# A change to a kernel

A Trainium2 kernel in raw Bass. Each change is traced through the code before it is run; then its result is given, and at the end why.

## The inputs

From the reference program:

~~~python
kernel_name = 'mk_audio_tower_d1_tok_audfeat768_r4_43c7cb'
~~~

The reference program's inputs, by name, type and shape:

~~~text
x: float32 [64, 256, 192]
L0_tok_gamma: float32 [192]
L0_tok_beta: float32 [192]
L0_tok_w: float32 [192]
L0_tok_b: float32 [1]
L0_attn_w_key: float32 [512, 192]
L0_attn_w_value: float32 [512, 192]
L0_attn_w_query: float32 [512, 192]
L0_attn_w_gate: float32 [8, 192]
L0_attn_w_out: float32 [192, 512]
L0_ffn_gate_w: float32 [192, 16]
L0_ffn_gate_b: float32 [16]
L0_ffn_bias: float32 [16]
L0_ffn_Wu: float32 [16, 192, 128]
L0_ffn_bu: float32 [16, 128]
L0_ffn_Wg: float32 [16, 192, 128]
L0_ffn_bg: float32 [16, 128]
L0_ffn_Wd: float32 [16, 128, 192]
L0_ffn_bd: float32 [16, 192]
L0_ffn_sWu: float32 [192, 128]
L0_ffn_sbu: float32 [128]
L0_ffn_sWg: float32 [192, 128]
L0_ffn_sbg: float32 [128]
L0_ffn_sWd: float32 [128, 192]
L0_ffn_sbd: float32 [192]
~~~

## The kernel

This version passes the check below. Parts that the changes do not touch are left out, as marked.

~~~python
from contextlib import ExitStack
import concourse.bass as bass
from concourse import mybir
B, N, D = 64, 256, 192
KEEP = int(N * 0.7)
STEPS = KEEP + KEEP % 2
TILES = STEPS // 2
TPC = 5
CHUNKS = TILES // TPC
CS = 2 * TPC
NH, DK = 8, 64
E, G, HID = 16, 8, 128
TOP = 4
SCALE = 2.5
EPS = 1e-5
DECAY, WRITE = 0.95, 0.1
HD = D // 2
R = CS * NH
CT = TPC * 128
HT = CT // 2
ROUNDS = (STEPS + 7) // 8
# ... lines 22 to 27 stand in the diff
BT2 = BLK // 128
ROOM = TOK + BLK
BLOCKS = (TOK * TOP - E) // BLK + E
BLOCKS += -BLOCKS % 4
ROWLEN = D + 2 * E
SKIP = 1.0e7
AHEAD = 4
WAW = 2 * 2 * HID
def tower(nc, a, out):
# ... lines 37 to 39 left out
    with es:
        sb = lambda name, shape, dt=f32: es.enter_context(nc.sbuf_tensor(name, shape, dt))
# ... lines 42 to 44 left out
        ident = sb("ident", [128, 128])
        wall = sb("wall", [128, E * WAW])
        wa = wall[0:HD, :]
        wd = sb("wd", [HID, E * D])
        swu = sb("swu", [HD, 2, HID])
        swg = sb("swg", [HD, 2, HID])
        swd = sb("swd", [HID, D])
        bu = sb("bu", [HID, E + 1])
        bg = sb("bg", [HID, E + 1])
        bd = sb("bd", [E + 1, D])
        tok4 = sb("tok4", [128, TILES])
        rank = sb("rank", [128, TOP])
        earlier = sb("earlier", [128, 128], bf16)
        earlier_in = sb("earlier_in", [128, 128])
        ones = sb("ones", [128, 128], bf16)
        carry = sb("carry", [128, E])
        base = sb("base", [128, E])
        blki = sb("blki", [1, BLOCKS])
        pad = sb("pad", [128, BT2, ROWLEN])
        epsc = sb("epsc", [128, 1])
        gw = sb("gw", [HD, 2, E])
        gb = sb("gb", [E, 1])
        rb = sb("rb", [128, E])
        iota = sb("iota", [128, E])
        causal = sb("causal", [R, CS])
        tdecay = sb("tdecay", [128, TPC])
        kv = sb("kv", [128, 4 * STEPS * NH])
        AT = kv[0:HD, 0:2 * STEPS * NH].rearrange("p (c n) -> p c n", c=2)
        BT = kv[0:HD, 2 * STEPS * NH:4 * STEPS * NH].rearrange("p (c n) -> p c n", c=2)
        W = sb("W", [HD, 2, D])
        taken = [0]
        def in_kv(p, n):
            lo = taken[0]
            taken[0] += n
            assert taken[0] <= 4 * STEPS * NH
            return kv[0:p, lo:lo + n]
        mhalf = sb("mhalf", [128, 128])
        xin = h[:, 0:XBUF * XC * D].rearrange("p (i n) -> p i n", i=XBUF)
        xst = h[:, TILES * D - 128 * 6:TILES * D].rearrange("p (n k) -> p n k", k=6)
# ... lines 84 to 86 left out
        xtmp = in_kv(128, 128)
        xvar = in_kv(128, 128)
        xrs = in_kv(128, 128)
        gam = in_kv(128, D)
        bet = in_kv(128, D)
        tw = in_kv(128, D)
        gamw = in_kv(128, D)
        tb = sb("tb", [128, 1])
# ... lines 95 to 101 stand in the diff
        odd = sb("odd", [B, TILES], u32)
        gidx = sb("gidx", [128, TILES + 2 * TPC], u32)
        kidx = sb("kidx", [S0, 2], u32)
        kone = sb("kone", [S0, 2, 1], u32)
        spare = [XBUF * XC * D]
        def in_h(p, x, y):
            lo = spare[0]
            spare[0] += x * y
            assert spare[0] <= TILES * D - 128 * 6
            return h[0:p, lo:lo + x * y].rearrange("p (x y) -> p x y", x=x)
        wk, wq, wv, woT = (in_h(128, 4, D) for _ in range(4))
        wgt = sb("wgt", [HD, 2, NH])
# ... lines 114 to 121 left out
        wdec = sb("wdec", [HD, STEPS])
# ... lines 123 to 125 left out
        rows = [sb(f"rows{u}", [128, TPC, ROWLEN]) for u in range(2)]
# ... lines 127 to 135 left out
        P = sb("P", [R, CT])
# ... lines 137 to 165 left out
        carryi = sb("carryi", [1, E], i32)
        tabe = sb("tabe", [1, BLOCKS])
        tabr = sb("tabr", [1, BLOCKS])
        tabei = sb("tabei", [1, BLOCKS], i32)
# ... lines 170 to 172 left out
        xb = [in_kv(128, BT2 * ROWLEN).rearrange("p (t n) -> p t n", t=BT2) for u in range(4)]
        wac = [in_kv(HD, WAW) for u in range(2)]
        wdc = [in_kv(HID, D) for u in range(2)]
        xT = [in_kv(HD, 2 * BLK).rearrange("p (k n) -> p k n", k=2) for u in range(2)]
        sub = [in_kv(HID, BLK) for u in range(2)]
        acb = [in_kv(HID, BLK) for u in range(2)]
# ... lines 179 to 181 left out
        dcur = [sb(f"dcur{u}", [128, BT2], u32) for u in range(4)]
        bcur = [sb(f"bcur{u}", [128, 2]) for u in range(4)]
        YW = TPC * TOP * D
        yin = [wall[:, u * YW:(u + 1) * YW].rearrange("p (j n) -> p j n", j=TPC) for u in range(2)]
        fin = hin
        X = [pb("X0", 128, 512), pb("X1", 128, 512)]
        O = [pb("O0", 128, 512), pb("O1", 128, 512)]
# ... lines 189 to 199 stand in the diff
        per_chunk = dict(gcur_done=1, st_a=1, st_b=1, mv_a=1, mv_b=1, sd_a=1, sd_b=1, rs_a=1, rs_b=1, shift_a=1, shift_b=1, xn_a=1, xn_b=1,
                         tp_a=TPC, tp_b=TPC, xT_a=TPC, xT_b=TPC, hx_done=1, abT_done=1, ab_tp=1, ab_done=1, s_mm=2, P_done=2,
                         o_mm=3, h1_done=2, w_mm=1, W_done=1, lgT_mm=2, lgT_done=2, lg_tp=1, mx_done=1, sub_done=1, ex_done=1,
                         sum_done=1, inv_done=1, prob_done=1, sel_done=1, gs_done=1, g8_done=1, gi_done=1, ghit_done=1,
                         gm_done=1, pen_done=1, msk_done=1, e8_done=1, ei_done=1, ehit_done=1, picked_done=1, wf_done=1,
                         pos_mm=1, row_done=1, carry_done=1, prod_done=1, slots_done=1, rk_prod=1, rk_sum=1, dest_done=1,
                         wT_tp=1, wT_done=1, up_mm=2, su_done=2, ac_done=2, y_mm=3, h_done=1)
        per_block = dict(b_tp=1, b_xT=1, b_wa=1, b_wd=1, b_cur=1, b_up=1, b_su=1, b_ac=1, b_down=1, b_y=1)
        names += list(per_chunk) + list(per_block)
        s = {n: sem(n) for n in names}
        def reach(name, m, k=None):
            per = {**per_chunk, **per_block}[name]
            return per * (m + AHEAD) + (per if k is None else k)
        def wait(eng, name, m, k=None):
            eng.wait_ge(s[name], reach(name, m, k))
        def wait_reg(eng, name, m, k=None):
            wait_alone(eng, s[name], reach(name, m, k))
        def wait_alone(eng, what, count):
            register = eng.to_reg(count)
            eng.wait_ge(s["weights"], NLOAD)
# ... lines 220 to 238 left out
        def resident(c):
            return h[:, bass.ds(c * (TPC * D), TPC * D)].rearrange("p (j d) -> p j d", d=D)
# ... lines 241 to 249 left out
        SCAT = 16 * TPC * TOP
        CREDIT = SCAT // 2
        YSC = 16 * BT2
        block = es.enter_context(nc.Block())
        @block.sync
        def _(sp):
            def load(dst, src):
                sp.dma_start(dst, src).then_inc(s["weights"], 16)
                loads.append(1)
            def xload(i):
# ... lines 260 to 309 stand in the diff
            sp.dma_start(sc[:, 0, :], score_d.rearrange("(b u) n -> b (u n)", u=2)).then_inc(s["score_in"], 16)
            sp.wait_ge(s["odd_ready"], 1)
            sp.dma_start(row0_d, rowi[0:1, 0:STEPS]).then_inc(s["row0_out"], 16)
            sp.dma_start(gidx[64:128, 0:TILES], odd[:, :]).then_inc(s["odd_moved"], 16)
# ... lines 314 to 334 stand in the diff
                sp.wait_ge(s[f"ysc{r}"], YSC * (BLOCKS // 4 + 1))
            sp.wait_ge(s["b_wa"], BLOCKS + AHEAD)
            yrows = yk.rearrange("(t k) d -> t (k d)", k=TOP)
            def load_y(c, u):
                sp.dma_start(yin[u], yrows[bass.ds(c * (TPC * 128), TPC * 128), :].rearrange("(j p) n -> p j n", p=128))\
                    .then_inc(s[f"yl{u}"], 16)
            outp = out.rearrange("b t d -> b (t d)")
            def store(c, u, last=False):
                for half in range(2):
                    src = fin[u][64 * half:64 * half + 64, :, :]
                    if last and half:
                        sp.dma_start(out[:, c * CS + 1:c * CS + 2 * TPC - 2:2, :], src[:, 0:TPC - 1, :]).then_inc(s[f"st{u}"], 16)
                    else:
                        dst = outp[:, bass.ds(c * (CS * D), CS * D)].rearrange("b (j w d) -> b j w d", w=2, d=D)[:, :, half, :] \
                            if not last else out[:, c * CS:c * CS + CS - 1:2, :]
                        sp.dma_start(dst, src).then_inc(s[f"st{u}"], 16)
            load_y(0, 0)
            load_y(1, 1)
            with sp.Fori(1, CHUNKS // 2) as it:
                for u in range(2):
                    sp.wait_ge(s[f"fin_done{u}"], it)
                    load_y(2 * it + u, u)
                    store(2 * it - 2 + u, u)
            for u in range(2):
                sp.wait_ge(s[f"fin_done{u}"], CHUNKS // 2)
                store(CHUNKS - 2 + u, u, last=(u == 1))
            for u in range(2):
                sp.wait_ge(s[f"st{u}"], 32 * (CHUNKS // 2))
        NLOAD = 16 * len(loads)
        @block.gpsimd
# ... lines 365 to 373 stand in the diff
                pool.indirect_dma_start(out=x0[:, i, :], out_offset=None, in_=xrows,
                                        in_offset=bass.IndirectOffsetOnAxis(ap=kone[:, i, :], axis=0)).then_inc(s["x0_in"], 16)
            pool.wait_ge(s["x0_mv"], 1)
            nc.gpsimd.tensor_scalar(x0r[:, :], x0mv[:, :, 1], EPS, None, ALU.add).then_inc(s["x0_rstd0"], 1)
            pool.wait_ge(s["x0_rstd0"], 1)
            nc.gpsimd.tensor_tensor(x0r[:, :], x0r[:, :], mhalf[0:S0, 0:2], ALU.pow).then_inc(s["x0_rstd"], 1)
            def gather(u):
                for j in range(TPC):
                    pool.indirect_dma_start(out=hin[u][:, j, :], out_offset=None, in_=xrows,
                                            in_offset=bass.IndirectOffsetOnAxis(ap=gcur[u][:, j:j + 1], axis=0)).then_inc(s[f"gath{u}"], 16)
# ... lines 384 to 389 stand in the diff
                for k in range(TOP):
                    for j in range(TPC):
                        pool.indirect_dma_start(out=lists, out_offset=bass.IndirectOffsetOnAxis(ap=slots[u][:, j, k:k + 1], axis=0),
                                                in_=rows[u][:, j, :], in_offset=None).then_inc(s[f"scat{u}"], 16)
            for c in range(3):
# ... lines 395 to 398 left out
            with pool.Fori(0, CHUNKS // 2 - 1) as i:
                for u in range(2):
                    c = 2 * i + u
                    wait_reg(pool, "hx_done", c + 1)
                    wait_reg(pool, "gcur_done", c + 3)
                    gather(1 - u)
# ... lines 405 to 416 stand in the diff
                    for t in range(BT2):
                        pool.indirect_dma_start(out=yk, out_offset=bass.IndirectOffsetOnAxis(ap=dcur[r][:, t:t + 1], axis=0),
                                                in_=yb[r][:, t, :], in_offset=None, bounds_check=TOK * TOP - 1,
                                                oob_is_err=False).then_inc(s[f"ysc{r}"], 16)
            with pool.Fori(1, CHUNKS // 2 + 1) as it:
                for u in range(2):
                    wait_alone(pool, s[f"yl{u}"], 16 * it)
                    y4 = yin[u].rearrange("p j (k d) -> p j k d", k=TOP)
                    nc.gpsimd.tensor_tensor(y4[:, :, 2, :], y4[:, :, 2, :], y4[:, :, 3, :], ALU.add).then_inc(s[f"half_done{u}"], 1)
# ... lines 426 to 432 stand in the diff
            v.memset(pad[:, :, 0:D + E], 0.0).then_inc(s["pad_ready"], 1)
            v.memset(pad[:, :, D + E:ROWLEN], SKIP).then_inc(s["pad_ready"], 1)
            v.memset(W[:, :, :], 0.0).then_inc(s["fills"], 1)
            v.memset(picked[:, :], 0.0).then_inc(s["fills"], 1)
            v.memset(wT[:, :], 1.0).then_inc(s["fills"], 1)
            v.memset(ones[:, :], 1.0).then_inc(s["fills"], 1)
# ... lines 439 to 449 stand in the diff
                    xt = xin[:, i % XBUF, k * D:(k + 1) * D]
                    last = v.bn_stats(xst[:, i * XC + k, :], xt)
                last.then_inc(s["stats_done"], 1)
                r = slice(i * XC, (i + 1) * XC)
                dve.wait_ge(s["stats_done"], i + 1)
                v.tensor_tensor(xtmp[:, r], xst[:, r, 1], xst[:, r, 4], ALU.add).then_inc(s["mean_half"], 1)
                dve.wait_ge(s["mean_half"], i + 1)
                v.tensor_scalar(xmean[:, r], xtmp[:, r], 0.5, None, ALU.mult).then_inc(s["mean_ready"], 1)
                dve.wait_ge(s["mean_ready"], i + 1)
                for k in range(XC):
                    xt = xin[:, i % XBUF, k * D:(k + 1) * D]
                    n = i * XC + k
# ... lines 462 to 498 stand in the diff
            v.tensor_copy(gidx[0:64, 0:TILES], rowi[:, 0:STEPS:2])
            v.tensor_copy(odd[:, :], rowi[:, 1:STEPS:2]).then_inc(s["odd_ready"], 1)
            dve.wait_ge(s["kidx_in"], 16)
            v.tensor_copy(kone[:, :, 0], kidx[:, :]).then_inc(s["kone_ready"], 1)
            dve.wait_ge(s["x0_in"], 32)
# ... lines 504 to 512 left out
            for i in range(2):
                last = v.tensor_scalar(x0n[:, i, :], x0[:, i, :], x0mv[:, i, 0:1], x0r[:, i:i + 1], ALU.subtract, ALU.mult)
            last.then_inc(s["x0_norm"], 1)
            for hh in range(NH):
                dve.wait_ge(s["gate_ready"], hh + 1)
                v.tensor_tensor(gate[:, :], gate[:, :], wdec[:, :], ALU.mult).then_inc(s["bt_scaled"], 1)
                dve.wait_ge(s["bt_scaled"], 3 * hh + 1)
                dve.wait_ge(s["at_mm"], 4 * hh + 4)
                for c in range(2):
                    dst = BT[:, c, :].rearrange("p (s k) -> p s k", k=NH)[:, :, hh]
                    v.tensor_tensor(dst, (V[c])[0:HD, 0:STEPS], gate[:, :], ALU.mult).then_inc(s["bt_scaled"], 1)
            def norm(hc, n, c):
# ... lines 525 to 535 left out
                if n == "a":
                    v.tensor_scalar(rs1[:, :], rs[n][:, :], 1.0, None, ALU.add)
                v.scalar_tensor_tensor(out=shift[n][:, :], in0=mv[n][:, :, 0], scalar=-1.0, in1=rs[n][:, :], op0=ALU.mult, op1=ALU.mult)\
# ... lines 539 to 543 left out
            def mask(c):
                for k in range(2):
                    wait(dve, "s_mm", c, k + 1)
                    wait(dve, "w_mm", c - 1)
                    dst = P[:, k * HT:(k + 1) * HT].rearrange("p (t b) -> p t b", b=64)
                    v.tensor_tensor(dst, U[k][0:R, 0:HT].rearrange("p (t b) -> p t b", b=64),
                                    _bc(causal[:, k * TPC:(k + 1) * TPC], 2, 64), ALU.mult).then_inc(s["P_done"], 1)
            def attend(c, tiles):
                wait(dve, "hx_done", c)
                hc = resident(c)
                for j in tiles:
                    wait(dve, "o_mm", c, j // 2 + 1)
                    last = v.scalar_tensor_tensor(out=hc[:, j, :], in0=tile_out(ATT, j), scalar=tdecay[:, j:j + 1],
                                                  in1=hc[:, j, :], op0=ALU.mult, op1=ALU.add)
                last.then_inc(s["h1_done"], 1)
            def advance(c):
# ... lines 560 to 563 left out
                v.scalar_tensor_tensor(out=Wf, in0=Wf, scalar=DECAY ** CS, in1=O[1][0:HD, 0:2 * D],
                                       op0=ALU.mult, op1=ALU.add).then_inc(s["W_done"], 1)
            pk = picked[:, 0:TPC * E].rearrange("p (j e) -> p j e", e=E)
            def choose(i, u, meanwhile):
# ... lines 568 to 572 left out
                v.tensor_tensor(lg[:, :, :], logits, _bc(mx[:, :], 2, E), ALU.subtract).then_inc(s["sub_done"], 1)
                meanwhile()
                wait(dve, "ex_done", c)
                v.tensor_reduce(rsum[:, :], ex[:, :, :], AX.X, ALU.add).then_inc(s["sum_done"], 1)
# ... lines 577 to 579 left out
                v.tensor_tensor(prob[:, :, :], ex[:, :, :], _bc(rinv[:, :], 2, E), ALU.mult).then_inc(s["prob_done"], 1)
                wait(dve, "prob_done", c)
                v.tensor_tensor(sel[:, :, :], prob[:, :, :], _bc(rb[:, :], 1, TPC), ALU.add).then_inc(s["sel_done"], 1)
                wait(dve, "sel_done", c)
                pair = sel[:, :, :].rearrange("p j (g u) -> p j g u", u=2)
                v.tensor_tensor(gs[:, :, :], pair[:, :, :, 0], pair[:, :, :, 1], ALU.add).then_inc(s["gs_done"], 1)
# ... lines 586 to 595 left out
                for k in range(TOP):
                    last = v.tensor_tensor(hitg[:, k, :, 0:G], _bc(gi[:, :, k], 2, G), _bc(iota[:, 0:G], 1, TPC), ALU.is_equal)
                last.then_inc(s["ghit_done"], 1)
                wait(dve, "ghit_done", c)
                v.tensor_reduce(gm[:, :, :], hit[:, :, :].rearrange("p j (k g) -> p j g k", k=TOP)[:, :, 0:G, :], AX.X, ALU.add)\
                    .then_inc(s["gm_done"], 1)
                wait(dve, "gm_done", c)
                v.tensor_scalar(gm[:, :, :], gm[:, :, :], -1.0, 1.0e30, ALU.add, ALU.mult).then_inc(s["pen_done"], 1)
                wait(dve, "pen_done", c)
                for w in range(2):
                    last = v.tensor_tensor(pair[:, :, :, w], pair[:, :, :, w], gm[:, :, :], ALU.add)
# ... lines 607 to 617 left out
                for k in range(TOP):
                    last = v.tensor_tensor(hit4[:, :, :, k], _bc(gi[:, :, k], 2, E), _bc(iota[:, :], 1, TPC), ALU.is_equal)
# ... lines 620 to 623 left out
            def place(i, u):
                c = 2 * i + u
                wait(dve, "picked_done", c)
                dve.wait_ge(s[f"scat{u}"], SCAT * i + CREDIT)
                v.scalar_tensor_tensor(out=rows[u][:, :, D:D + E], in0=pk, scalar=SCALE,
                                       in1=prob[:, :, :], op0=ALU.mult, op1=ALU.mult).then_inc(s["wf_done"], 1)
# ... lines 630 to 632 left out
                v.tensor_tensor(flat, hflat, _bc(rank[:, :], 1, TPC * E), ALU.mult).then_inc(s["rk_prod"], 1)
                wait(dve, "rk_prod", c)
                v.tensor_reduce(slotrow[:, :, :].rearrange("p j e -> p (j e)"), flat, AX.X, ALU.add).then_inc(s["rk_sum"], 1)
                wait(dve, "rk_sum", c)
                v.tensor_tensor(rows[u][:, :, D + E:ROWLEN], slotrow[:, :, :], _bc(tok4[:, bass.ds(c * TPC, TPC)], 2, E), ALU.add)\
                    .then_inc(s["dest_done"], 1)
                wait(dve, "pos_mm", c)
                wait(dve, "carry_done", c - 1)
                wait(dve, "dest_done", c)
                v.tensor_tensor(slotrow[:, :, :], V[1][:, HT:HT + TPC * E].rearrange("p (j e) -> p j e", e=E),
                                _bc(carry[:, :], 1, TPC), ALU.add).then_inc(s["row_done"], 1)
                wait(dve, "row_done", c)
                v.tensor_tensor(carry[:, :], V[1][:, HT + TPC * E:HT + (TPC + 1) * E], carry[:, :], ALU.add).then_inc(s["carry_done"], 1)
                v.tensor_tensor(flat, hflat, _bc(slotrow[:, :, :].rearrange("p j e -> p (j e)"), 2, TOP), ALU.mult)\
                    .then_inc(s["prod_done"], 1)
                wait(dve, "prod_done", c)
                with nc.allow_low_precision(reason="row numbers: whole, below 2 ** 24"):
                    v.tensor_reduce(slots[u][:, :, :], prod[:, :, :].rearrange("p j (e k) -> p j k e", k=TOP), AX.X, ALU.add)\
                        .then_inc(s["slots_done"], 1)
            def shared_product(c):
                for k in range(2):
                    wait(dve, "su_done", c, k + 1)
                    v.scalar_tensor_tensor(out=ac[:, k, :], in0=V[k][:, 0:HT], scalar=bg[:, E:E + 1], in1=su[:, k, :],
                                           op0=ALU.add, op1=ALU.mult).then_inc(s["ac_done"], 1)
            def shared_out(c):
                hc = resident(c)
                for g in range(3):
                    wait(dve, "y_mm", c, g + 1)
                    part = hc[:, 2 * g:min(2 * g + 2, TPC), :].rearrange("p j d -> p (j d)")
                    last = v.tensor_tensor(part, SHA[g][:, 0:part.shape[1]], part, ALU.add)
                last.then_inc(s["h_done"], 1)
            def turn(i, u, enters=True, attends=True):
                c = 2 * i + u
                if enters:
                    enter(i + 1, u)
                if attends:
# ... lines 669 to 674 stand in the diff
                    advance(c + 1)
                if enters:
                    mask(c + 2)
                shared_out(c)
            dve.wait_ge(s["fills"], 9)
# ... lines 680 to 684 left out
            advance(0)
            mask(1)
            norm(resident(0), "b", 0)
            with dve.Fori(0, CHUNKS // 2 - 1) as i:
                turn(i, 0)
# ... lines 690 to 702 stand in the diff
            after(v.tensor_scalar(cnti[:, :], cnti[:, :], BLK.bit_length() - 1, None, ALU.logical_shift_right))
            after(v.tensor_copy(nblk[:, :], cnti[:, :]))
            after(v.tensor_tensor_scan(cum[:, :], one1[:, :], nblk[:, :], 0.0, ALU.mult, ALU.add))
            after(v.tensor_scalar(skipd[:, :], nblk[:, :], -float(BLK), float(ROOM), ALU.mult, ALU.add))
            past = big.rearrange("p (i e) -> p i e", e=E)
            after(v.tensor_tensor(past, _bc(cum[:, :], 1, BLOCKS), _bc(blki[:, :], 2, E), ALU.is_le))
            after(v.tensor_reduce(tabe[:, :], past, AX.X, ALU.add))
            after(v.tensor_tensor(past, past, _bc(skipd[:, :], 1, BLOCKS), ALU.mult))
            after(v.tensor_reduce(tabr[:, :], past, AX.X, ALU.add))
            after(v.scalar_tensor_tensor(out=tabr[:, :], in0=blki[:, :], scalar=float(BLK), in1=tabr[:, :], op0=ALU.mult, op1=ALU.add))
            after(v.tensor_scalar(tabri[:, :], tabr[:, :], float(E * ROOM), None, ALU.min))
            after(v.tensor_scalar(tabei[:, :], tabe[:, :], float(E - 1), None, ALU.min))
            v.engine_nop().then_inc(s["tables_set"], 1)
            def prepare(i, r):
                b = 4 * i + r
                e = dve.value_load(tabei[0:1, bass.ds(b, 1)], min_val=0, max_val=E - 1)
# ... lines 719 to 726 stand in the diff
            def product(i, r):
                b = 4 * i + r
                wait(dve, "b_su", b)
                wait(dve, "b_cur", b)
                wait(dve, "b_down", b - 2)
# ... lines 732 to 738 stand in the diff
            pipeline(dve, prepare, product, scaled)
            def finish(c, u, it, first):
                if not first:
                    dve.wait_ge(s[f"st{u}"], 32 * it - 32)
                dve.wait_ge(s[f"yl{u}"], 16 * it)
                y4 = yin[u].rearrange("p j (k d) -> p j k d", k=TOP)
                v.tensor_tensor(fin[u][:, :, :], y4[:, :, 0, :], y4[:, :, 1, :], ALU.add).then_inc(s[f"pair_done{u}"], 1)
                dve.wait_ge(s[f"pair_done{u}"], 2 * it - 1)
                v.tensor_tensor(fin[u][:, :, :], fin[u][:, :, :], h[:, bass.ds(c * (TPC * D), TPC * D)].rearrange("p (j d) -> p j d", d=D),
                                ALU.add).then_inc(s[f"pair_done{u}"], 1)
                dve.wait_ge(s[f"pair_done{u}"], 2 * it)
                dve.wait_ge(s[f"half_done{u}"], it)
                v.tensor_tensor(fin[u][:, :, :], fin[u][:, :, :], y4[:, :, 2, :], ALU.add).then_inc(s[f"fin_done{u}"], 1)
            dve.wait_ge(s["gath0"], 16 * TPC * (CHUNKS // 2 + 1))
            for u in range(2):
                finish(u, u, 1, True)
            with dve.Fori(2, CHUNKS // 2 + 1) as it:
# ... lines 756 to 758 left out
        def _(act):
            ac_ = nc.scalar
            act.wait_ge(s["weights"], NLOAD)
            for m, dst in enumerate((Gm, Hm)):
                for hh in range(NH):
                    n = m * NH + hh
                    act.wait_ge(s["gh_mm"], n + 1)
                    ac_.activation(dst[:, :, hh, :], O[n % 2][0:HD, 0:2 * D].rearrange("p (c d) -> p c d", c=2), ACT.Copy)\
                        .then_inc(s["gh_copied"], 1)
            for c in range(2):
                last = ac_.activation(wgtb[:, c, :, :], _bc(wgt[:, c, :], 2, HD), ACT.Copy)
# ... lines 770 to 778 left out
            for hh in range(NH):
# ... lines 780 to 783 left out
                for c in range(2):
                    act.wait_ge(s["at_mm"], 4 * hh + c + 1)
                    dst = AT[:, c, :].rearrange("p (s k) -> p s k", k=NH)[:, :, hh]
                    ac_.activation(dst, U[c][0:HD, 0:STEPS], ACT.Copy).then_inc(s["at_copied"], 1)
# ... lines 788 to 792 left out
            def apply(dst, src, scale, n):
                for j in range(TPC):
                    last = ac_.activation(dst[:, j, 0:D], src[:, j, :], ACT.Identity, scale=scale[:, j:j + 1], bias=shift[n][:, j:j + 1])
# ... lines 796 to 804 left out
            def experts_rows(i, u):
                c = 2 * i + u
                scaled, scattered = act.to_reg(reach("shift_b", c)), act.to_reg(SCAT * i + CREDIT)
                act.wait_ge(s["weights"], NLOAD)
                act.wait_ge(s["shift_b"], scaled)
                act.wait_ge(s[f"scat{u}"], scattered)
# ... lines 811 to 816 left out
            def keys_in(c):
# ... lines 818 to 820 left out
                ac_.activation(BTc[:, :, :], BT[:, :, bass.ds(c * R, R)], ACT.Copy).then_inc(s["abT_done"], 1)
            def indices(i, u):
                act.wait_ge(s[f"gath{u}"], 16 * TPC * i)
                ac_.activation(gcur[u][:, :], gidx[:, bass.ds((2 * i + u) * TPC, TPC)], ACT.Copy).then_inc(s["gcur_done"], 1)
# ... lines 825 to 829 left out
            def logits_out(c):
                for k in range(2):
                    wait(act, "lgT_mm", c, k + 1)
                    wait(act, "lg_tp", c - 1)
                    ac_.activation(lgT[:, k * HT:(k + 1) * HT], X[k][0:E, 0:HT], ACT.Identity, bias=gb[:, :]).then_inc(s["lgT_done"], 1)
# ... lines 835 to 837 left out
            def shared(c):
                for k in range(2):
                    wait(act, "up_mm", c, k + 1)
                    wait(act, "ac_done", c - 1)
                    ac_.activation(su[:, k, :], U[k][:, 0:HT], ACT.Silu, bias=bu[:, E:E + 1]).then_inc(s["su_done"], 1)
# ... lines 843 to 893 left out
            def prepare(i, r):
# ... lines 895 to 900 left out
                wait(act, "b_down", b - 2)
                ac_.activation(wdc[r % 2][:, :], wd[:, bass.ds(e * D, D)], ACT.Copy).then_inc(s["b_wd"], 1)
            def silu(i, r):
                b = 4 * i + r
                wait(act, "b_cur", b)
                wait(act, "b_up", b)
                wait(act, "b_ac", b - 2)
                ac_.activation(sub[r % 2][:, :], U[r % 2][:, 0:BLK], ACT.Silu, bias=bcur[r][:, 0:1]).then_inc(s["b_su"], 1)
            pipeline(act, prepare, silu, None)
        @block.tensor
        def _(pe):
            mm = nc.tensor.matmul
            pe.wait_ge(s["weights"], NLOAD)
# ... lines 914 to 949 left out
            pe.wait_ge(s["fills"], 9)
# ... lines 951 to 1004 left out
            def shared(c, attends):
                wait(pe, "ac_done", c - 1)
                wait(pe, "h_done", c - 1)
                wait(pe, "P_done", c + 1 if attends else c)
                wait(pe, "carry_done", c - 1)
# ... lines 1010 to 1022 left out
            def weights(c, u, enters):
# ... lines 1024 to 1029 left out
            def down(c, attends):
                wait(pe, "wT_done", c)
                wait(pe, "ac_done", c)
                wait(pe, "carry_done", c)
                acf = ac[:, :, :].rearrange("p k n -> p (k n)")
                for j in range(TPC):
# ... lines 1036 to 1038 left out
                    last = mm(tile_out(SHA, j), wT[:, j * 128:(j + 1) * 128], bd[:, :], start=False, stop=True)
                    if j % 2 or j == TPC - 1:
                        last.then_inc(s["y_mm"], 1)
            def turn(i, u, enters=True, attends=True):
                c = 2 * i + u
                if attends:
# ... lines 1045 to 1047 left out
                if attends:
                    outputs(c + 1, (2, 3))
                logits_back(c)
                if attends:
                    outputs(c + 1, (4,))
                shared(c, attends)
                if attends:
# ... lines 1055 to 1059 left out
                weights(c, u, enters)
                if enters:
                    scores(c + 2)
                down(c, attends)
# ... lines 1064 to 1072 left out
            with pe.Fori(0, CHUNKS // 2 - 1) as i:
                turn(i, 0)
                turn(i, 1)
            turn(CHUNKS // 2 - 1, 0, enters=False)
            turn(CHUNKS // 2 - 1, 1, enters=False, attends=False)
            pe.wait_ge(s["h_done"], CHUNKS + AHEAD)
            def flip(i, r):
# ... lines 1080 to 1082 left out
                for t in range(BT2):
                    for k in range(2):
                        last = nc.tensor.transpose(X[r % 2][0:HD, (2 * t + k) * 128:(2 * t + k + 1) * 128],
                                                   xb[r][:, t, k * HD:(k + 1) * HD], ident[:, :])
                last.then_inc(s["b_tp"], 1)
            def project(i, r):
# ... lines 1089 to 1092 left out
                for m in range(2):
                    for k in range(2):
                        last = mm(U[r % 2][:, m * BLK:(m + 1) * BLK], wac[r % 2][:, (2 * m + k) * HID:(2 * m + k + 1) * HID],
                                  xT[r % 2][:, k, :], start=(k == 0), stop=(k == 1))
                last.then_inc(s["b_up"], 1)
            def project_down(i, r):
# ... lines 1099 to 1101 left out
                wait(pe, "b_y", b - 2)
# ... lines 1103 to 1105 left out
                last.then_inc(s["b_down"], 1)
            pipeline(pe, flip, project, project_down)
_INS = ['x', 'L0_tok_gamma', 'L0_tok_beta', 'L0_tok_w', 'L0_tok_b', 'L0_attn_w_key', 'L0_attn_w_value', 'L0_attn_w_query',
        'L0_attn_w_gate', 'L0_attn_w_out', 'L0_ffn_gate_w', 'L0_ffn_gate_b', 'L0_ffn_bias', 'L0_ffn_Wu', 'L0_ffn_bu', 'L0_ffn_Wg',
        'L0_ffn_bg', 'L0_ffn_Wd', 'L0_ffn_bd', 'L0_ffn_sWu', 'L0_ffn_sbu', 'L0_ffn_sWg', 'L0_ffn_sbg', 'L0_ffn_sWd', 'L0_ffn_sbd']
_TURNED = ('L0_attn_w_gate', 'L0_attn_w_out', 'L0_ffn_bu', 'L0_ffn_bg')
def shape_constants():
    import numpy as np
    f = np.float32
    t = np.arange(STEPS)
    step = np.arange(R) // NH
    half = (np.arange(128) >= 64).astype(int)
# ... lines 1118 to 1124 stand in the diff
        "c_tok4": (TOP * (np.arange(TILES)[None, :] * 128 + np.arange(128)[:, None])).astype(f),
        "c_rank": np.tile(np.arange(TOP, dtype=f), (128, 1)),
        "c_base": np.tile(np.arange(E, dtype=f) * ROOM, (128, 1)),
        "c_blki": np.arange(BLOCKS, dtype=f)[None, :],
        "c_earlier": np.triu(np.ones((128, 128), f), 1),
        "c_iota": np.tile(np.arange(E, dtype=f), (128, 1)),
    }
def kernel(**inputs):
    import numpy as np
# ... lines 1134 to 1137 left out
    given = {n: np.ascontiguousarray(np.asarray(inputs[n]).T if n in _TURNED else inputs[n]) for n in _INS}
    given.update(shape_constants())
    for name, v in given.items():
        arrays[f"in_{name}"] = v
        aps[name] = nc.dram_tensor(f"in_{name}", v.shape, mybir.dt.from_np(v.dtype), kind="ExternalInput").ap()
    out = nc.dram_tensor("out_0", (B, KEEP, D), mybir.dt.float32, kind="ExternalOutput").ap()
    tower(nc, aps, out)
    return run_bass_kernel_spmd(nc, [arrays], core_ids=[0]).results[0]["out_0"]
~~~

## The check

Each version is built for the chip and then run in the instruction-level simulator with its race detector on. The run must end, and the outputs must be finite and agree with the reference within bounds. A version can fail by a data race, a semaphore race, a deadlock, NaN or inf, wrong values, a read of memory that it has not written, or a refusal by the build. The simulator fills memory that was never written with NaN and refuses most reads of bytes that still belong to an earlier tile.

## Change 1, to the kernel above

~~~diff
--- before.py
+++ after.py
@@ -22,6 +22,7 @@
 XC = 8
 XCHUNKS = 128 // XC
 XBUF = 3
+GROUPS = ((0, 64), (64, 96), (96, 112), (112, 128))
 S0 = STEPS // 2
 TOK = TILES * 128
 BLK = 256
@@ -95,7 +96,7 @@
         tcon = sb("tcon", [128, 1])
         tcon2 = sb("tcon2", [128, 1])
         sc = in_kv(B, 2 * N).rearrange("p (k n) -> p k n", k=2)
-        m8 = sb("m8", [B, 8])
+        top = [sb(f"top{u}", [B, 8]) for u in range(2)]
         idx = sb("idx", [B, ROUNDS * 8], u32)
         rowbase = sb("rowbase", [B, 1])
         rowi = sb("rowi", [B, ROUNDS * 8], u32)
@@ -189,11 +190,11 @@
         U = [pb("U0", 128, 512), pb("U1", 128, 512)]
         V = [pb("V0", 128, 512), pb("V1", 128, 512)]
         score_d = nc.dram_tensor("score_d", [128, 128], f32, kind="Internal").ap()
-        lists = nc.dram_tensor("lists", [E * ROOM + BLK, ROWLEN], f32, kind="Internal").ap()
+        lists = nc.dram_tensor("lists", [E * ROOM + BLK + 4 * 128, ROWLEN], f32, kind="Internal").ap()
         yk = nc.dram_tensor("yk", [TOK * TOP, D], f32, kind="Internal").ap()
         row0_d = nc.dram_tensor("row0_d", [1, STEPS], u32, kind="Internal").ap()
-        names = """weights x_loaded0 x_loaded1 x_loaded2 x_used stats_done mean_half mean_ready dot_done gamw_ready
-        tcon_ready fold_ready var_ready rstd_ready score_ready score_out score_in top8 top8i top8r rowi_ready
+        names = """firsts weights x_loaded0 x_loaded1 x_loaded2 x_used stats_done mean_half mean_ready dot_done gamw_ready
+        tcon_ready fold_ready var_ready rstd_ready mhalf_ready score_ready score_out score_in top8 top8i top8r rowi_ready
         odd_ready odd_moved row0_out kidx_in kone_ready x0_in x0_stats x0_mv x0_rstd0 x0_rstd x0_norm x0_tp x0_copied
         wgtb_ready gh_mm gh_copied at_mm at_copied gate_mm gate_ready bt_scaled fills pad_ready pads table
         gath0 gath1 scat0 scat1 xl0 xl1 xl2 xl3 ysc0 ysc1 ysc2 ysc3 yl0 yl1 st0 st1 fin_done0 fin_done1 half_done0 half_done1 pair_done0 pair_done1 tables_set tail_mult""".split()
@@ -260,50 +261,51 @@
                 sp.dma_start(xin[:, i % XBUF, :], a["x"].rearrange("b (u n) d -> (b u) (n d)", u=2)
                              [:, i * XC * D:(i + 1) * XC * D]).then_inc(s[f"x_loaded{i % XBUF}"], 16)
             row = lambda v, p: v.rearrange("(a n) -> a n", a=1).to_broadcast([p, v.shape[0]])
-            load(gam[:, :], row(a["L0_tok_gamma"], 128))
-            load(tw[:, :], row(a["L0_tok_w"], 128))
-            xload(0)
-            xload(1)
-            xload(2)
-            load(bet[:, :], row(a["L0_tok_beta"], 128))
-            load(tb[:, :], row(a["L0_tok_b"], 128))
-            load(ident[:, :], a["c_ident"])
-            load(rowbase[:, :], a["c_rowbase"])
-            load(mhalf[:, :], a["c_mhalf"])
-            load(wk[:, :, :], a["L0_attn_w_key"].rearrange("(c p) d -> p c d", p=128))
-            load(wq[:, :, :], a["L0_attn_w_query"].rearrange("(c p) d -> p c d", p=128))
-            load(wv[:, :, :], a["L0_attn_w_value"].rearrange("(c p) d -> p c d", p=128))
-            load(woT[:, :, :], a["L0_attn_w_out"].rearrange("(c p) d -> p c d", p=128))
-            load(wgt[:, :, :], a["L0_attn_w_gate"].rearrange("(c p) k -> p c k", p=HD))
-            load(wdec[:, :], a["c_wdec"])
-            load(causal[:, :], a["c_causal"])
-            load(tdecay[:, :], a["c_tdecay"])
-            load(iota[:, :], a["c_iota"])
-            load(gw[:, :, :], a["L0_ffn_gate_w"].rearrange("(c p) e -> p c e", p=HD))
-            load(gb[:, :], a["L0_ffn_gate_b"].rearrange("(e o) -> e o", o=1))
-            load(rb[:, :], row(a["L0_ffn_bias"], 128))
-            load(bd[0:E, :], a["L0_ffn_bd"])
-            load(bd[E:E + 1, :], row(a["L0_ffn_sbd"], 1))
-            load(tok4[:, :], a["c_tok4"])
-            load(rank[:, :], a["c_rank"])
-            load(base[:, :], a["c_base"])
-            load(blki[:, :], a["c_blki"])
-            load(earlier_in[:, :], a["c_earlier"])
-            load(bu[:, 0:E], a["L0_ffn_bu"])
-            load(bg[:, 0:E], a["L0_ffn_bg"])
-            load(bu[:, E:E + 1], a["L0_ffn_sbu"].rearrange("(h o) -> h o", o=1))
-            load(bg[:, E:E + 1], a["L0_ffn_sbg"].rearrange("(h o) -> h o", o=1))
+            for dst, src in ((gam, a["L0_tok_gamma"]), (tw, a["L0_tok_w"]), (bet, a["L0_tok_beta"]), (tb, a["L0_tok_b"])):
+                sp.dma_start(dst[:, :], row(src, 128)).then_inc(s["firsts"], 16)
+            for i in range(XBUF):
+                xload(i)
             wav = wa.rearrange("p (e m c n) -> p m c e n", e=E, m=2, c=2)
+            weights = [
+                (ident[:, :], a["c_ident"]),
+                (rowbase[:, :], a["c_rowbase"]),
+                (wk[:, :, :], a["L0_attn_w_key"].rearrange("(c p) d -> p c d", p=128)),
+                (wq[:, :, :], a["L0_attn_w_query"].rearrange("(c p) d -> p c d", p=128)),
+                (wv[:, :, :], a["L0_attn_w_value"].rearrange("(c p) d -> p c d", p=128)),
+                (woT[:, :, :], a["L0_attn_w_out"].rearrange("(c p) d -> p c d", p=128)),
+                (wgt[:, :, :], a["L0_attn_w_gate"].rearrange("(c p) k -> p c k", p=HD)),
+                (wdec[:, :], a["c_wdec"]),
+                (causal[:, :], a["c_causal"]),
+                (tdecay[:, :], a["c_tdecay"]),
+                (iota[:, :], a["c_iota"]),
+                (gw[:, :, :], a["L0_ffn_gate_w"].rearrange("(c p) e -> p c e", p=HD)),
+                (gb[:, :], a["L0_ffn_gate_b"].rearrange("(e o) -> e o", o=1)),
+                (rb[:, :], row(a["L0_ffn_bias"], 128)),
+                (bd[0:E, :], a["L0_ffn_bd"]),
+                (bd[E:E + 1, :], row(a["L0_ffn_sbd"], 1)),
+                (tok4[:, :], a["c_tok4"]),
+                (rank[:, :], a["c_rank"]),
+                (base[:, :], a["c_base"]),
+                (blki[:, :], a["c_blki"]),
+                (earlier_in[:, :], a["c_earlier"]),
+                (bu[:, 0:E], a["L0_ffn_bu"]),
+                (bg[:, 0:E], a["L0_ffn_bg"]),
+                (bu[:, E:E + 1], a["L0_ffn_sbu"].rearrange("(h o) -> h o", o=1)),
+                (bg[:, E:E + 1], a["L0_ffn_sbg"].rearrange("(h o) -> h o", o=1)),
+                (wd[:, :].rearrange("p (e d) -> p e d", e=E), a["L0_ffn_Wd"].rearrange("e h d -> h e d")),
+                (swu[:, :, :], a["L0_ffn_sWu"].rearrange("(c p) n -> p c n", p=HD)),
+                (swg[:, :, :], a["L0_ffn_sWg"].rearrange("(c p) n -> p c n", p=HD)),
+                (swd[:, :], a["L0_ffn_sWd"]),
+            ]
             for m, name in enumerate(("L0_ffn_Wu", "L0_ffn_Wg")):
                 for c in range(2):
-                    load(wav[:, m, c, :, :], a[name][:, c * HD:(c + 1) * HD, :].rearrange("e p n -> p e n"))
-            load(wd[:, :].rearrange("p (e d) -> p e d", e=E), a["L0_ffn_Wd"].rearrange("e h d -> h e d"))
-            load(swu[:, :, :], a["L0_ffn_sWu"].rearrange("(c p) n -> p c n", p=HD))
-            load(swg[:, :, :], a["L0_ffn_sWg"].rearrange("(c p) n -> p c n", p=HD))
-            load(swd[:, :], a["L0_ffn_sWd"])
+                    weights.append((wav[:, m, c, :, :], a[name][:, c * HD:(c + 1) * HD, :].rearrange("e p n -> p e n")))
+            share = -(-len(weights) // (XCHUNKS - XBUF))
             for i in range(XBUF, XCHUNKS):
                 sp.wait_ge(s["x_used"], i - XBUF + 1)
                 xload(i)
+                for dst, src in weights[(i - XBUF) * share:(i - XBUF + 1) * share]:
+                    load(dst, src)
             sp.wait_ge(s["score_ready"], 1)
             sp.dma_start(score_d, xdot[:, :]).then_inc(s["score_out"], 16)
             sp.wait_ge(s["score_out"], 16)
@@ -314,21 +316,20 @@
             sp.wait_ge(s["row0_out"], 16)
             sp.dma_start(kidx[:, :], row0_d.rearrange("a (p i) -> (a p) i", i=2)).then_inc(s["kidx_in"], 16)
             sp.wait_ge(s["table"], 1)
+            sp.wait_ge(s["pad_ready"], 2)
+            for e in range(E):
+                end = sp.value_load(carryi[0:1, e:e + 1], min_val=0, max_val=E * ROOM)
+                sp.dma_start(lists[bass.ds(end, BLK), :].rearrange("(t p) d -> p t d", p=128), pad[:, :, :]).then_inc(s["pads"], 16)
+            sp.wait_ge(s["pads"], 16 * E)
             for u in range(2):
                 sp.wait_ge(s[f"scat{u}"], SCAT * (CHUNKS // 2) + CREDIT)
-            for e in range(4, E):
-                end = sp.value_load(carryi[0:1, e:e + 1], min_val=0, max_val=E * ROOM)
-                sp.dma_start(lists[bass.ds(end, BLK), :].rearrange("(t p) d -> p t d", p=128), pad[:, :, :]).then_inc(s["pads"], 16)
-            sp.wait_ge(s["pads"], 16 * (E - 4))
-            for r in range(4):
-                sp.wait_ge(s[f"ysc{r}"], YSC)
             sp.wait_ge(s["tables_set"], 1)
             with sp.Fori(0, BLOCKS // 4) as i:
                 for r in range(4):
                     b = 4 * i + r
                     first = sp.value_load(tabri[0:1, bass.ds(b, 1)], min_val=0, max_val=E * ROOM)
                     wait(sp, "b_tp", b - 4)
-                    wait(sp, "b_cur", b - 4)
+                    wait(sp, "b_y", b - 4)
                     sp.dma_start(xb[r][:, :, :], lists[bass.ds(first, BLK), :].rearrange("(t p) d -> p t d", p=128))\
                         .then_inc(s[f"xl{r}"], 16)
             for r in range(4):
@@ -365,9 +366,12 @@
         def _(pool):
             for name, per in {**per_chunk, **per_block}.items():
                 pool.sem_inc(s[name], AHEAD * per)
+            nc.gpsimd.memset(mhalf[:, :], -0.5).then_inc(s["mhalf_ready"], 1)
+            pool.wait_ge(s["mhalf_ready"], 1)
+            for g, (lo, hi) in enumerate(GROUPS):
+                pool.wait_ge(s["var_ready"], g + 1)
+                nc.gpsimd.tensor_tensor(xrs[:, lo:hi], xvar[:, lo:hi], mhalf[:, lo:hi], ALU.pow).then_inc(s["rstd_ready"], 1)
             pool.wait_ge(s["weights"], NLOAD)
-            pool.wait_ge(s["var_ready"], 1)
-            nc.gpsimd.tensor_tensor(xrs[:, :], xvar[:, :], mhalf[:, :], ALU.pow).then_inc(s["rstd_ready"], 1)
             xrows = a["x"].rearrange("b n d -> (b n) d")
             pool.wait_ge(s["kone_ready"], 1)
             for i in range(2):
@@ -384,6 +388,9 @@
             pool.wait_ge(s["pad_ready"], 2)
             for u in range(2):
                 pool.dma_start(lists[E * ROOM + 128 * u:E * ROOM + 128 * u + 128, :], pad[:, u, :]).then_inc(s[f"scat{u}"], CREDIT)
+            for r in range(4):
+                lo = E * ROOM + BLK + 128 * r
+                pool.dma_start(lists[lo:lo + 128, :], pad[:, 0, :]).then_inc(s[f"ysc{r}"], YSC)
             def scatter(c, u):
                 wait_reg(pool, "xn_b", c)
                 wait_reg(pool, "slots_done", c)
@@ -405,12 +412,6 @@
                     scatter(c, u)
             for u in range(2):
                 scatter(CHUNKS - 2 + u, u)
-            pool.wait_ge(s["table"], 1)
-            for u in range(2):
-                pool.wait_ge(s[f"scat{u}"], SCAT * (CHUNKS // 2) + CREDIT)
-            for e in range(4):
-                end = pool.value_load(carryi[0:1, e:e + 1], min_val=0, max_val=E * ROOM)
-                pool.dma_start(lists[bass.ds(end, BLK), :].rearrange("(t p) d -> p t d", p=128), pad[:, :, :]).then_inc(s[f"ysc{e}"], YSC)
             with pool.Fori(0, BLOCKS // 4) as i:
                 for r in range(4):
                     wait_reg(pool, "b_y", 4 * i + r)
@@ -426,7 +427,7 @@
         @block.vector
         def _(dve):
             v = nc.vector
-            dve.wait_ge(s["weights"], NLOAD)
+            dve.wait_ge(s["firsts"], 64)
             v.tensor_tensor(gamw[:, :], gam[:, :], tw[:, :], ALU.mult).then_inc(s["gamw_ready"], 1)
             v.scalar_tensor_tensor(out=xscr[:, :], in0=bet[:, :], scalar=1.0, in1=tw[:, :], op0=ALU.mult, op1=ALU.mult,
                                    accum_out=tcon[:, :]).then_inc(s["tcon_ready"], 1)
@@ -439,11 +440,18 @@
             v.memset(one1[:, :], 1.0).then_inc(s["fills"], 1)
             v.memset(epsc[:, :], EPS).then_inc(s["fills"], 1)
             v.memset(gidx[:, TILES:], 0).then_inc(s["fills"], 1)
-            v.tensor_copy(carry[:, :], base[:, :]).then_inc(s["fills"], 1)
-            v.tensor_copy(earlier[:, :], earlier_in[:, :]).then_inc(s["fills"], 1)
             dve.wait_ge(s["tcon_ready"], 1)
             v.tensor_tensor(tcon2[:, :], tcon[:, :], tb[:, :], ALU.add).then_inc(s["tcon_ready"], 1)
             dve.wait_ge(s["gamw_ready"], 1)
+            def fold(g, r):
+                v.tensor_tensor(xtmp[:, r], xst[:, r, 1], xst[:, r, 4], ALU.subtract).then_inc(s["fold_ready"], 1)
+                v.tensor_tensor(xvar[:, r], xst[:, r, 2], xst[:, r, 5], ALU.add).then_inc(s["fold_ready"], 1)
+                dve.wait_ge(s["fold_ready"], 4 * g + 2)
+                v.tensor_tensor(xtmp[:, r], xtmp[:, r], xtmp[:, r], ALU.mult).then_inc(s["fold_ready"], 1)
+                v.tensor_scalar(xvar[:, r], xvar[:, r], 1.0 / D, EPS, ALU.mult, ALU.add).then_inc(s["fold_ready"], 1)
+                dve.wait_ge(s["fold_ready"], 4 * g + 4)
+                v.scalar_tensor_tensor(out=xvar[:, r], in0=xtmp[:, r], scalar=0.25, in1=xvar[:, r], op0=ALU.mult, op1=ALU.add)\
+                    .then_inc(s["var_ready"], 1)
             for i in range(XCHUNKS):
                 dve.wait_ge(s[f"x_loaded{i % XBUF}"], 16 * (i // XBUF + 1))
                 for k in range(XC):
@@ -462,37 +470,40 @@
                     last = v.scalar_tensor_tensor(out=xt, in0=xt, scalar=xmean[:, n:n + 1], in1=gamw[:, :],
                                                   op0=ALU.subtract, op1=ALU.mult, accum_out=xdot[:, n:n + 1])
                 last.then_inc(s["x_used"], 1)
-            v.tensor_tensor(xtmp[:, :], xst[:, :, 1], xst[:, :, 4], ALU.subtract).then_inc(s["fold_ready"], 1)
-            v.tensor_tensor(xvar[:, :], xst[:, :, 2], xst[:, :, 5], ALU.add).then_inc(s["fold_ready"], 1)
-            dve.wait_ge(s["fold_ready"], 2)
-            v.tensor_tensor(xtmp[:, :], xtmp[:, :], xtmp[:, :], ALU.mult).then_inc(s["fold_ready"], 1)
-            v.tensor_scalar(xvar[:, :], xvar[:, :], 1.0 / D, EPS, ALU.mult, ALU.add).then_inc(s["fold_ready"], 1)
-            dve.wait_ge(s["fold_ready"], 4)
-            v.scalar_tensor_tensor(out=xvar[:, :], in0=xtmp[:, :], scalar=0.25, in1=xvar[:, :], op0=ALU.mult, op1=ALU.add)\
-                .then_inc(s["var_ready"], 1)
-            dve.wait_ge(s["rstd_ready"], 1)
-            dve.wait_ge(s["var_ready"], 1)
+                for g, (lo, hi) in enumerate(GROUPS):
+                    if hi == (i + 1) * XC:
+                        fold(g, slice(lo, hi))
+            dve.wait_ge(s["rstd_ready"], len(GROUPS))
+            dve.wait_ge(s["var_ready"], len(GROUPS))
+            folds = 4 * len(GROUPS)
             v.tensor_tensor(xtmp[:, :], xrs[:, :], xrs[:, :], ALU.mult).then_inc(s["fold_ready"], 1)
-            dve.wait_ge(s["fold_ready"], 5)
+            dve.wait_ge(s["fold_ready"], folds + 1)
             v.tensor_tensor(xtmp[:, :], xtmp[:, :], xvar[:, :], ALU.mult).then_inc(s["fold_ready"], 1)
-            dve.wait_ge(s["fold_ready"], 6)
+            dve.wait_ge(s["fold_ready"], folds + 2)
             v.tensor_scalar(xtmp[:, :], xtmp[:, :], -0.5, 1.5, ALU.mult, ALU.add).then_inc(s["fold_ready"], 1)
             dve.wait_ge(s["x_used"], XCHUNKS)
             v.tensor_tensor(xdot[:, :], xdot[:, :], xrs[:, :], ALU.mult).then_inc(s["fold_ready"], 1)
-            dve.wait_ge(s["fold_ready"], 8)
+            dve.wait_ge(s["fold_ready"], folds + 4)
             v.tensor_tensor(xdot[:, :], xdot[:, :], xtmp[:, :], ALU.mult).then_inc(s["fold_ready"], 1)
-            dve.wait_ge(s["fold_ready"], 9)
+            dve.wait_ge(s["fold_ready"], folds + 5)
             dve.wait_ge(s["tcon_ready"], 2)
             v.tensor_scalar(xdot[:, :], xdot[:, :], tcon2[:, :], None, ALU.add).then_inc(s["score_ready"], 1)
+            dve.wait_ge(s["weights"], NLOAD)
+            v.tensor_copy(carry[:, :], base[:, :]).then_inc(s["fills"], 1)
+            v.tensor_copy(earlier[:, :], earlier_in[:, :]).then_inc(s["fills"], 1)
             dve.wait_ge(s["score_in"], 16)
             for r in range(ROUNDS):
-                cur, nxt = sc[:, r % 2, :], sc[:, (r + 1) % 2, :]
+                cur, nxt, m8 = sc[:, r % 2, :], sc[:, (r + 1) % 2, :], top[r % 2]
                 if r:
                     dve.wait_ge(s["top8r"], r)
+                if r >= 2:
+                    dve.wait_ge(s["top8i"], r - 1)
                 v.max(m8[:, :], cur).then_inc(s["top8"], 1)
                 dve.wait_ge(s["top8"], r + 1)
+                if r:
+                    dve.wait_ge(s["top8i"], r)
+                v.match_replace(nxt, m8[:, :], cur, -3.0e38).then_inc(s["top8r"], 1)
                 v.max_index(idx[:, 8 * r:8 * r + 8], m8[:, :], cur).then_inc(s["top8i"], 1)
-                v.match_replace(nxt, m8[:, :], cur, -3.0e38).then_inc(s["top8r"], 1)
             dve.wait_ge(s["top8i"], ROUNDS)
             v.tensor_scalar(rowi[:, :], idx[:, :], rowbase[:, :], None, ALU.add).then_inc(s["rowi_ready"], 1)
             dve.wait_ge(s["rowi_ready"], 1)
@@ -669,6 +680,9 @@
                     attend(c + 1, range(4))
                 choose(i, u, (lambda: attend(c + 1, (4,))) if attends else (lambda: None))
                 place(i, u)
+                if not attends:
+                    dve.wait_ge(s["carry_done"], CHUNKS + AHEAD)
+                    v.tensor_copy(carryi[:, :], carry[0:1, :]).then_inc(s["table"], 1)
                 shared_product(c)
                 if attends:
                     norm(resident(c + 1), "b", c + 1)
@@ -690,13 +704,11 @@
                 turn(i, 1)
             turn(CHUNKS // 2 - 1, 0, enters=False)
             turn(CHUNKS // 2 - 1, 1, enters=False, attends=False)
-            dve.wait_ge(s["carry_done"], CHUNKS + AHEAD)
             step = [0]
             def after(ins):
                 step[0] += 1
                 ins.then_inc(s["tail_mult"], 1)
                 dve.wait_ge(s["tail_mult"], step[0])
-            v.tensor_copy(carryi[:, :], carry[0:1, :]).then_inc(s["table"], 1)
             after(v.scalar_tensor_tensor(out=cnt[:, :], in0=carry[0:1, :], scalar=float(BLK - 1), in1=base[0:1, :], op0=ALU.add,
                                          op1=ALU.subtract))
             after(v.tensor_copy(cnti[:, :], cnt[:, :]))
@@ -719,8 +731,6 @@
                 wait(dve, "b_up", b - 2)
                 v.tensor_copy(wac[r % 2][:, :], wa[:, bass.ds(e * WAW, WAW)]).then_inc(s["b_wa"], 1)
                 dve.wait_ge(s[f"xl{r}"], 16 * (i + 1))
-                dve.wait_ge(s[f"ysc{r}"], YSC * (i + 1))
-                v.tensor_copy(dcur[r][:, :], xb[r][:, :, bass.ds(D + E + e, 1)].rearrange("p t o -> p (t o)"))
                 v.tensor_copy(wcur[r][:, :], xb[r][:, :, bass.ds(D + e, 1)].rearrange("p t o -> p (t o)"))
                 v.tensor_copy(bcur[r][:, 0:1], bu[:, bass.ds(e, 1)])
                 v.tensor_copy(bcur[r][:, 1:2], bg[:, bass.ds(e, 1)]).then_inc(s["b_cur"], 1)
@@ -732,7 +742,11 @@
                 v.scalar_tensor_tensor(out=acb[r % 2][:, :], in0=U[r % 2][:, BLK:2 * BLK], scalar=bcur[r][:, 1:2],
                                        in1=sub[r % 2][:, :], op0=ALU.add, op1=ALU.mult).then_inc(s["b_ac"], 1)
             def scaled(i, r):
-                wait(dve, "b_down", 4 * i + r)
+                b = 4 * i + r
+                e = dve.value_load(tabei[0:1, bass.ds(b, 1)], min_val=0, max_val=E - 1)
+                dve.wait_ge(s[f"ysc{r}"], YSC * (i + 1))
+                v.tensor_copy(dcur[r][:, :], xb[r][:, :, bass.ds(D + E + e, 1)].rearrange("p t o -> p (t o)"))
+                wait(dve, "b_down", b)
                 for t in range(BT2):
                     last = v.tensor_scalar(yb[r][:, t, :], O[r % 2][:, t * D:(t + 1) * D], wcur[r][:, t:t + 1], None, ALU.mult)
                 last.then_inc(s["b_y"], 1)
@@ -1118,7 +1132,6 @@
     return {
         "c_ident": np.eye(128, dtype=f),
         "c_rowbase": (np.arange(B) * N).astype(f)[:, None],
-        "c_mhalf": np.full((128, 128), -0.5, f),
         "c_wdec": np.tile((WRITE * DECAY ** (-(t % CS + 1.0))).astype(f), (HD, 1)),
         "c_causal": (step[:, None] < np.arange(CS)[None, :]).astype(f),
         "c_tdecay": (DECAY ** (2.0 * np.arange(TPC)[None, :] + half[:, None])).astype(f),
~~~

### Trace

1. Hunks in order.
 - GROUPS added, four column ranges over 128.
 - `m8` becomes `top[0..1]`, each [64, 8].
 - `lists` grows by 512 rows. Semaphores `firsts` and `mhalf_ready` are new.
 - SP: gam, tw, bet, tb go on `firsts`; the other loads are interleaved with `xload`. The pads for all experts move to SP, ahead of the `scat` waits. The xb reload waits `b_y` instead of `b_cur`.
 - Pool: memset of `mhalf`, grouped pow, four early DMAs crediting `ysc{r}`, pad writes removed.
 - DVE: starts on `firsts`; `fold` per group; `carry`/`earlier` copies moved; top-8 order swapped; `carryi` copy moved into the last turn; `dcur` copy and `ysc` wait moved from `prepare` to `scaled`.
 - The host constant `c_mhalf` is removed.

2. Constants: KEEP=179, STEPS=180, TILES=90, CHUNKS=18, TOK=11520, ROOM=11776, BT2=2, YSC=32, SCAT=320, CREDIT=160.

3. First loads. Four DMAs of 16 give 64, and `dve.wait_ge(s["firsts"], 64)` needs the full total, so all four have landed. DVE then reads gam, tw, bet and tb, plus its own memsets. The scoring loop reads only xin, gamw and statistics. rowbase, base and earlier_in are first read after the later `dve.wait_ge(s["weights"], NLOAD)`. No early reader is left.

4. Are all weights loaded? The list has 29 entries plus 4 for Wu/Wg, 33 in all. XCHUNKS-XBUF = 13 and share = ceil(33/13) = 3. Trips i=3..13 take 3 each (33), and 14 and 15 take empty slices. NLOAD = 528 from `len(loads)`, computed after the SP body. SP waits for `x_used` up to 13, which DVE gives without weights. PE, ACT and later Pool wait on weights, and DVE needs none of them before its own weights wait except Pool's pow, which now precedes Pool's weights wait. There is no cycle.

5. `mhalf`: Pool writes all [128, 128] and waits `mhalf_ready` 1 before reading. The later x0 pow is on Pool too. Readers in omitted lines cannot be seen.

6. `fold`. Ends 64, 96, 112 and 128 match i = 7, 11, 13 and 15. At i=7, `stats_done` 8 and `mean_ready` 8 have been waited, so xst columns 0..63 are complete and xtmp's mean reads are over. Counts for g=0: two increments, wait 2, two more, wait 4. For g=3: base 12, waits 14 and 16. var_ready reaches 4. Pool waits g+1 and reads only that group's columns, while DVE's next fold writes other columns. Afterwards folds=16, with waits 17, 18, 20 and 21 against op increments 17, 18, 19, 20, 21; the old numbers 5, 6, 8, 9 shift by 12. DVE waits `rstd_ready` 4 before reading xrs and overwriting xtmp. Consistent.

7. `fills`: the total must stay 9. Two copies moved, none were dropped, and both come before `score_in` in DVE order. Printed waiters want 9 and sit later. DVE reaches these copies once weights arrive, which does not depend on fills.

8. Top-8, r=0: max writes top0, wait top8 1, match_replace writes sc1, max_index reads sc0/top0. r=1: top8r 1, max writes top1. match_replace will overwrite sc0, read by max_index of round 0; the wait top8 2 already covers that read, since max of round 1 is issued after that max_index, and `dve.wait_ge(s["top8i"], r)` with r=1 proves it again. r=2: top0 is overwritten after `top8i` ≥ 1, meaning round 0's index is done. Last r=22: top8i ≥ 21 before max, ≥ 22 before match_replace; then the final wait of 23 before rowi. max_index and match_replace both only read cur and m8, so the swap keeps the values.

9. Pads early. Can a pad DMA touch a row that a pending scatter writes? `carryi` is copied after carry_done reaches CHUNKS+AHEAD = 22 (4 credit + 18), the final value. Every scattered slot of expert e is below its final carry, and pads write end..end+255. With count ≤ 11520, end+256 ≤ the region's 11776 rows, so neighbours are untouched. For these DMA writes to `lists` in DRAM, disjoint bytes need no order. SP waits table 1 and pad_ready 2 before reading, then pads 128 (8 DMAs) and both scat totals before any xb read. The removed Pool waits covered only its own pads and this scat total; DVE receives the latter through xl.

10. Credit DMAs. Rows E*ROOM+256+128r, the last ending at E*ROOM+768, which equals the new size. xb reads start at most at E*ROOM and span 256 rows, so they never meet these rows. The spare 256 rows are still written by the u DMAs on scat. The completion increment 32 is a multiple of 16, allowed. ysc: credit 32, then two scatters of 16 per trip; DVE waits 32(i+1) before b_y, and the next scatters follow b_y, so no later increment can stand in. SP's final wait 32*(BLOCKS/4+1) still fits.

11. `dcur` in `scaled`. It reads xb[r] after xl was waited in `prepare`. Reload of xb for block b waits b_y(b-4): reach is b+1, and for b=0..3 the credit 4 suffices; b=4 needs 5, block 0's b_y. The DVE copy precedes the b_y instruction on its FIFO queue, with an explicit `b_down` wait between. Pool reads dcur after b_y. Overwrite of dcur and yb comes after the ysc wait, which proves the old scatter finished.

12. What did `prepare` lose with the ysc wait? bcur[r] is rewritten while ACT silu(b-4) might read it. DVE waited `b_su` for b-4 in `product`, and xl for b needs b_y(b-4), after that product. wcur is used by DVE alone. Closed by the xl wait.

13. Could waiting b_y(b-4) hang? PE flip(b) now needs project_down(b-4) issued earlier. `pipeline` is not printed, but DVE's old `prepare` waited ysc(i+1), hence b_y(b-4), and passed; so its stage lag is below four blocks, and PE uses the same helper. No cycle follows.

14. Register pressure: one more `value_load` per `scaled`, eight in SP. The loads are of the passing form; the limit is not printed. SBUF grows by 32 bytes a partition. Semaphores number about 146 of the 256 on the core that the Trainium skill gives in its overview, of which some are reserved.

15. The last turn: the `carryi` copy reads `carry` after the last carry_done; later `shared_product` and `shared_out` do not write it. In the tail `carry` is only read.

16. Forecast: no fault found. The riskiest new access is the early pad write beside pending scatters, closed by the final carry value; next is the xb read in `scaled`, closed by `wait(sp, "b_y", b - 4)`. Remaining doubt lies in register use and omitted lines. A pass is expected.

Verdict before the run: it passes the check (chance of passing: 85 in 100).

### Result

The version passed the check.

## Why change 1 passed

A near version failed with a data race:

~~~text
RaceCondition: Single-core race (core 0)
WRITE(m8) without proper synchronization with prior op READ(m8) which is DVE instruction #331, but this WRITE is only synchronized with DVE instructions through #330.
Prior Instruction I-1477 : DVE MaxIndex out=[dt.uint32@idx_set:[[184, 64], [1, 8]]] in=[dt.float32@m8_set:[[8, 64], [1, 8]], dt.float32@kv_set+1600:[[5760, 64], [1, 256]]]  update:S[top8i]++1
Current Instruction I-1479 : DVE Max wait:S[top8r]>=1 out=[dt.float32@m8_set:[[8, 64], [1, 8]]] in=[dt.float32@kv_set+1856:[[5760, 64], [1, 256]]]  update:S[top8]++1
~~~

From that version to this one:

~~~diff
--- before.py
+++ after.py
@@ -97,5 +97,5 @@
         tcon2 = sb("tcon2", [128, 1])
         sc = in_kv(B, 2 * N).rearrange("p (k n) -> p k n", k=2)
-        m8 = sb("m8", [B, 8])
+        top = [sb(f"top{u}", [B, 8]) for u in range(2)]
         idx = sb("idx", [B, ROUNDS * 8], u32)
         rowbase = sb("rowbase", [B, 1])
@@ -494,9 +494,13 @@
             dve.wait_ge(s["score_in"], 16)
             for r in range(ROUNDS):
-                cur, nxt = sc[:, r % 2, :], sc[:, (r + 1) % 2, :]
+                cur, nxt, m8 = sc[:, r % 2, :], sc[:, (r + 1) % 2, :], top[r % 2]
                 if r:
                     dve.wait_ge(s["top8r"], r)
+                if r >= 2:
+                    dve.wait_ge(s["top8i"], r - 1)
                 v.max(m8[:, :], cur).then_inc(s["top8"], 1)
                 dve.wait_ge(s["top8"], r + 1)
+                if r:
+                    dve.wait_ge(s["top8i"], r)
                 v.match_replace(nxt, m8[:, :], cur, -3.0e38).then_inc(s["top8r"], 1)
                 v.max_index(idx[:, 8 * r:8 * r + 8], m8[:, :], cur).then_inc(s["top8i"], 1)
@@ -1129,5 +1133,4 @@
         "c_ident": np.eye(128, dtype=f),
         "c_rowbase": (np.arange(B) * N).astype(f)[:, None],
-        "c_mhalf": np.full((128, 128), -0.5, f),
         "c_wdec": np.tile((WRITE * DECAY ** (-(t % CS + 1.0))).astype(f), (HD, 1)),
         "c_causal": (step[:, None] < np.arange(CS)[None, :]).astype(f),
~~~

The easiest place to break is the reordered top-8 loop. `match_replace` now precedes `max_index`, so the next round's `dve.wait_ge(s["top8r"], r)` no longer covers the index read. In the earlier passing kernel `max_index` came first on the DVE queue, and waiting for the later `match_replace` covered it.

The near version kept one `m8`. The message names that pair: `Max` with `wait:S[top8r]>=1` overwrites `m8` while synchronized only through #330, and `MaxIndex`, the reader, is #331. The deciding rule comes from the message: a wait covers its producer and earlier DVE instructions, not the one issued after. The Trainium skill's VectorE page likewise warns that the DRAIN does not make a same-engine read-after-write safe.

Here round 1 writes the other `top` buffer. From round 2, `dve.wait_ge(s["top8i"], r - 1)` proves that round r-2 has finished with the buffer being reused. The score halves form a similar pair, as `match_replace` of round r writes the half that `max_index` of round r-1 reads, but there the wait on `top8` for `Max` of round r, which is issued after that `max_index`, already covers the read. `dve.wait_ge(s["top8i"], r)` proves it a second time. A version with two buffers but without that wait was not run. The simulator's pass does not settle chip behaviour.

The trace in hindsight. The forecast was right. Step 8 decided it: it tracks both `top` buffers and both score halves, and its counts for r=22 (21, 22, then 23) recount correctly.

Step 9 is false at "then pads 128 (8 DMAs)": E is 16, so SP issues 16 pad DMAs and waits for 256. Step 14 is false at "eight in SP": the pad loop makes 16 `value_load` calls on SP, four more than the 12 before. Neither touches the race argument.

Step 13 rested on the left-out `pipeline`, and step 14 left register use open. The pass settles that the build accepts the registers and that the new `b_y` wait does not hang in the simulator.

To carry over. When two same-engine instructions sharing an input are swapped, check that a later wait still covers the second one's reads, for every buffer reused in the next round: here `m8`, which lost its cover, and the score halves, which kept it through the wait on `top8`.
